# A change to a kernel

A Trainium2 kernel in Tile. Each change is traced through the code before it is run; then its result is given, and at the end why.

## The inputs

The reference program's inputs, by name, type and shape:

~~~text
x: float32 [64, 128, 256]
ctx_1024: float32 [64, 128, 256]
mask_BxS2_ik0: int32 [64, 128]
g_xattn: float32 [1]
g_ffn: float32 [1]
L0_xattn_Wq: float32 [256, 256]
L0_xattn_bq: float32 [256]
L0_xattn_Wk: float32 [256, 256]
L0_xattn_bk: float32 [256]
L0_xattn_Wv: float32 [256, 256]
L0_xattn_bv: float32 [256]
L0_ffn_Wg: float32 [8, 256]
L0_ffn_W1: float32 [8, 512, 256]
L0_ffn_W2: float32 [8, 256, 512]
L0_ffn_W3: float32 [8, 512, 256]
~~~

## The kernel

This version passes the check below. Parts that the changes do not touch are left out, as marked.

~~~python
import math
from contextlib import ExitStack
import concourse.bass as bass
import concourse.tile as tile
from concourse import bass_isa, mybir
from concourse._compat import with_exitstack
from concourse.masks import make_identity
F32 = mybir.dt.float32
F32R = mybir.dt.float32r
BF16 = mybir.dt.bfloat16
F16 = mybir.dt.float16
I32 = mybir.dt.int32
AF = mybir.ActivationFunctionType
ALU = mybir.AluOpType
AX = mybir.AxisListType
PSUM = bass.MemoryType.PSUM
DRAM = bass.MemoryType.DRAM
P = 128
B, S, D = 64, 128, 256
N = B * S
H, DH = 16, 16
E, HID = 8, 512
CAP = N // E
GB = 4
NG = B // GB
GT = GB * S
ROW = D + E
EPS = 1e-5
SCALE = 1.0 / math.sqrt(10.0)
LEAD_A, LEAD_S, LEAD_C = 12.0, 4.0, 2.0
RAMP_0, RAMP_A, RAMP_S, STEP_R, SHRINK_A = -5.0, 2.6, 0.3, 0.5, 0.0
LO_POOL, HI_DVE = (1, 2), (0, 1)
FAR = 16384.0
def share(part, n):
    return n * part[0] % part[1] < part[0]
@with_exitstack
def gated_xattn_moe_kernel(
# ... lines 38 to 54 left out
):
    nc = tc.nc
    cp = ctx.enter_context(tc.tile_pool(name="const", bufs=1))
    dram = ctx.enter_context(tc.tile_pool(name="dram", bufs=1, space=DRAM))
    table = dram.tile([N, ROW], F32, name="table")
    ident = cp.tile([P, P], F32, name="ident")
    make_identity(nc, ident)
    tg = cp.tile([P, 2], F32, name="tg")
    ones = cp.tile([P, P], F32, name="ones")
    nc.vector.memset(ones, 1.0)
    neg_half = cp.tile([P, GB], F32, name="neg_half")
    nc.vector.memset(neg_half, -0.5)
    scores = cp.tile([P, GT], F32, name="scores")
    wts = {}
    def load_expert(e):
        w1_sb = wp.tile([P, 2, HID], F32, name="w1_sb", tag="w1")
        w3_sb = wp.tile([P, 2, HID], F32, name="w3_sb", tag="w3")
        w2_sb = wp.tile([P, HID // P, D], F32, name="w2_sb", tag="w2")
        nc.sync.dma_start(out=w1_sb, in_=w1[e])
        nc.sync.dma_start(out=w3_sb, in_=w3[e])
        nc.sync.dma_start(out=w2_sb, in_=w2[e])
        wts[e] = (w1_sb, w3_sb, w2_sb)
    def split_expert(e):
        pairs = []
        for i, t in enumerate(wts.pop(e)):
            h = wp.tile(list(t.shape), F32R, name=f"wh{i}", tag=f"wh{i}")
            l = wp.tile(list(t.shape), F32R, name=f"wl{i}", tag=f"wl{i}")
            for c in range(2):
                cs = slice(c * t.shape[1] // 2, (c + 1) * t.shape[1] // 2)
                nc.scalar.copy(h[:, cs], t[:, cs])
                nc.gpsimd.tensor_tensor(l[:, cs], t[:, cs], h[:, cs].bitcast(F32), ALU.subtract)
            pairs.append((h, l))
        return pairs
    with ExitStack() as ph1:
        def pool(name, bufs, **kw):
            return ph1.enter_context(tc.tile_pool(name=name, bufs=bufs, **kw))
# ... lines 91 to 95 left out
        st0 = ph0.enter_context(tc.tile_pool(name="stage", bufs=1))
        x_ld, c_ld = {}, {}
        def load_group(g):
            x_g = xp.tile([P, GB, D], F32, name="x_g", tag="x_g")
            nc.sync.dma_start(
                out=x_g, in_=x[g * GT : (g + 1) * GT, :].rearrange("(t p) d -> p t d", p=P)
            )
            c_g = lp.tile([P, 2, GT], F32, name="c_g", tag="c_g")
            nc.sync.dma_start(out=c_g, in_=ctxT[g])
            x_ld[g], c_ld[g] = x_g, c_g
        mi = st0.tile([B, S], I32, name="mi")
        nc.sync.dma_start(out=mi, in_=mask.rearrange("o (b s) -> (o b) s", s=S))
        load_group(0)
        w_raw = st0.tile([P, 3, 2, D], F32, name="w_raw")
        for i in (1, 0, 2):
            nc.sync.dma_start(out=w_raw[:, i], in_=wqkv[:, i])
        b_raw = st0.tile([P, 3, 2], F32, name="b_raw")
        nc.sync.dma_start(out=b_raw, in_=biases)
        g_sb = c1.tile([P, 2], F32, name="g_sb")
        nc.sync.dma_start(out=g_sb, in_=gates.to_broadcast([P, 2]))
        mr = st0.tile([3 * NG, GT], I32, name="mr")
# ... lines 117 to 120 left out
        cst = c1.tile([3 * NG, 1], F32, name="cst")
        nc.sync.dma_start(out=cst, in_=consts)
        wg_sb = c1.tile([P, 2, E], F32, name="wg_sb")
        nc.sync.dma_start(out=wg_sb, in_=wg)
        nc.scalar.activation(tg, g_sb, AF.Tanh)
        def two(t, nm):
            h = c1.tile([P, 2, D], F32R, name=f"{nm}_h")
            l = c1.tile([P, 2, D], F32R, name=f"{nm}_l")
            nc.scalar.copy(h, t)
            nc.vector.tensor_tensor(l, t, h.bitcast(F32), ALU.subtract)
            return h, l
        wk_2 = two(w_raw[:, 1], "wk")
        neg_id = c1.tile([P, P], BF16, name="neg_id")
        nc.vector.tensor_scalar(neg_id, ident, -1.0, None, ALU.mult)
        id_bf = c1.tile([P, P], BF16, name="id_bf")
        nc.vector.tensor_copy(id_bf, ident)
        ones_w = c1.tile([3, GT], BF16, name="ones_w")
# ... lines 138 to 140 left out
        bp = c1.tile([P, 3, 2, 3], BF16, name="bp")
        rest = st0.tile([P, 3, 2], F32, name="rest")
# ... lines 143 to 146 left out
        b_parts = c1.tile([3, 3, D], BF16, name="b_parts")
        def bias_rows():
            b_ps = ps_mm.tile([3, 3, D], BF16, name="b_ps", tag="mm")
            for i in range(3):
                for c in range(2):
                    nc.tensor.transpose(b_ps[:, i, c * P : (c + 1) * P], bp[:, i, c, :], id_bf)
            nc.scalar.copy(b_parts, b_ps)
        wq_s = c1.tile([P, 2, D], F32, name="wq_s")
        nc.vector.tensor_scalar(wq_s, w_raw[:, 0], SCALE, None, ALU.mult)
        wv_f = st0.tile([P, 2, D], F32, name="wv_f")
        nc.vector.tensor_scalar(wv_f, w_raw[:, 2], tg[:, 0:1], None, ALU.mult)
        wv_2 = two(wv_f, "wv")
        mf = st0.tile([B, S], F32, name="mf")
        nc.vector.tensor_scalar(mf, mi, 0.0, None, ALU.not_equal)
        some = st0.tile([B, 1], F32, name="some")
        nc.vector.tensor_reduce(some, mf, AX.X, ALU.max)
        some_w = st0.tile([B, P], F32, name="some_w")
        nc.vector.tensor_copy(some_w, some.to_broadcast([B, P]))
        live_ps = ps_mm.tile([P, GT], F32, name="live_ps", tag="mm")
        nc.tensor.matmul(live_ps[:, :B], some_w, ident[:B, :B], start=True, stop=True)
        live = c1.tile([P, B], F32, name="live")
        nc.vector.tensor_copy(live, live_ps[:, :B])
        live_bf = c1.tile([3, B], BF16, name="live_bf")
        nc.vector.tensor_copy(live_bf, live[0:3, :])
        mb = st0.tile([3 * NG, GT], BF16, name="mb")
        nc.vector.tensor_scalar(mb, mr, 0.0, cst, ALU.is_equal, ALU.mult)
        mb_d = dram.tile([3, N], BF16, name="mb_d")
# ... lines 174 to 180 left out
        pp = pool("post", 2)
        pp1 = pool("post1", 1)
        sp = pool("small", 4)
        hp = pool("head", 3)
# ... lines 185 to 188 left out
        NR, MR, XR = 96, 99, 102
        NST = 4
        qst = [kp.tile([P, H, HT2], BF16, name=f"qst{i}") for i in range(NST)]
        kst = [kp.tile([P, H, HT2], BF16, name=f"kst{i}") for i in range(NST)]
        def layernorm(dst, src, keep=None):
            st = sp.tile([P, GB, 6], F32, name="st", tag="st")
            mv = sp.tile([P, GB, 2], F32, name="mv", tag="mv")
            for j in range(GB):
                nc.vector.bn_stats(st[:, j, :], src[:, j, :])
                nc.vector.bn_aggr(mv[:, j, :], st[:, j, :])
            nm = sp.tile([P, GB], F32, name="nm", tag="nm")
            nc.vector.tensor_scalar(nm, mv[:, :, 0], -1.0, None, ALU.mult)
            ve = sp.tile([P, GB], F32, name="ve", tag="ve")
            nc.vector.tensor_scalar(ve, mv[:, :, 1], EPS, None, ALU.add)
            rstd = sp.tile([P, GB], F32, name="rstd", tag="rstd")
            nc.gpsimd.tensor_tensor(rstd, ve, neg_half, ALU.pow)
            if keep is not None:
                nc.gpsimd.tensor_tensor(rstd, rstd, keep, ALU.mult)
            for j in range(GB):
                nc.gpsimd.tensor_scalar(
                    dst[:, j, :], src[:, j, :], nm[:, j : j + 1], rstd[:, j : j + 1],
                    ALU.add, ALU.mult,
                )
        def transpose_rows(dst, src, c):
            ps = ps_mm.tile([P, GT], F32, name="ps_tr", tag="mm")
            for j in range(GB):
                nc.tensor.transpose(
                    ps[:, j * P : (j + 1) * P], src[:, j, c * P : (c + 1) * P], ident
                )
            nc.scalar.copy(dst[:, c, :], ps)
        def three(ps, outs):
            for t in range(3):
                nc.scalar.copy(outs[t], ps)
                if t < 2:
                    nc.tensor.matmul(
                        ps, neg_id, outs[t], start=False, stop=True, skip_group_check=True
                    )
        vals, halves_q, halves_k, x1s = {}, {}, {}, {}
        def stage_a(g):
            box = {}
            def norm():
                if g + 1 < NG:
                    load_group(g + 1)
                xn = ap1.tile([P, GB, D], F32, name=f"xn{g}", tag="xn")
                layernorm(xn, x_ld[g], live[:, g * GB : (g + 1) * GB])
                box["xn"] = xn
                ch = cp2.tile([P, 2, GT], F32R, name=f"ch{g}", tag="ch")
                cl = cp2.tile([P, 2, GT], F32R, name=f"cl{g}", tag="cl")
                c_g = c_ld.pop(g)
                for c in range(2):
                    nc.vector.tensor_copy(ch[:, c], c_g[:, c])
                    nc.gpsimd.tensor_tensor(
                        cl[:, c], c_g[:, c], ch[:, c].bitcast(F32), ALU.subtract
                    )
                box["c"] = ch, cl
                box["xnT"] = ap1.tile([P, 2, GT], F32, name=f"xnT{g}", tag="xnT")
                box["q"] = qp1.tile([P, 3, 2, GT], BF16, name=f"q_parts{g}", tag="q_parts")
                box["k"] = qp1.tile([P, 3, 2, GT], BF16, name=f"k_parts{g}", tag="k_parts")
                box["qd"] = dram.tile([3, DH, H, GT], BF16, name=f"qd{g}")
                box["kd"] = dram.tile([3, DH, H, GT], BF16, name=f"kd{g}")
                va = vp.tile([P, GB, H, 3, DH + 1], BF16, name=f"va{g}", tag="va")
                nc.gpsimd.memset(va[:, :, :, 0, DH], 1.0)
                nc.gpsimd.memset(va[:, :, :, 1:3, DH], 0.0)
                vals[g] = va
            def turn(c):
                transpose_rows(box["xnT"], box["xn"], c)
            def query(c):
                ps = ps_mm.tile([P, GT], F32, name=f"pq{g}", tag="mm")
# ... lines 257 to 267 left out
            def key(c):
                ps = ps_mm.tile([P, GT], F32, name=f"pk{g}", tag="mm")
# ... lines 270 to 282 left out
            def value(jj):
                ps = ps_mm.tile([P, 2, D], F32, name=f"pv{g}", tag="mm")
# ... lines 285 to 289 left out
                for i in range(2):
                    tok = slice((2 * jj + i) * P, (2 * jj + i + 1) * P)
                    n = 0
                    for a, w in ((ch, wv_2[0]), (cl, wv_2[0]), (ch, wv_2[1])):
                        for cc in range(2):
                            nc.tensor.matmul(
                                ps[:, i], a[:, cc, tok], w[:, cc, :],
                                start=False, stop=(i == 1 and n == 5),
                            )
                            n += 1
                va = vals[g]
                v4 = ps.rearrange("p j (h d) -> p j h d", d=DH)
                for t in range(3):
                    out_t = va[:, 2 * jj : 2 * jj + 2, :, t, :DH]
                    nc.scalar.copy(out_t, v4)
                    if t < 2:
                        for i in range(2):
                            nc.tensor.matmul(
                                v4[:, i], neg_id, out_t[:, i], start=False, stop=True,
                                skip_group_check=True,
                            )
            def put(nm):
                for t in range(3):
                    nc.sync.dma_start(
                        out=box[nm + "d"][t].rearrange("(c d) h k -> (d h) c k", c=2),
                        in_=box[nm][:, t],
                    )
# ... lines 317 to 321 left out
        def stacks(hf, box):
            g = hf // 2
            tok = slice((hf % 2) * HT2, (hf % 2 + 1) * HT2)
            q, k = qst[hf % NST], kst[hf % NST]
            if hf < NST:
                for t in (q[NR:MR], k[MR:XR]):
                    nc.sync.dma_start(out=t.rearrange("r h k -> r (h k)"), in_=ones_row)
            r = 0
            for n in (3, 2, 1):
                nc.sync.dma_start(
                    out=k[r : r + DH * n], in_=box["kd"][0:n, :, :, tok],
                )
                nc.sync.dma_start(
                    out=q[r : r + DH * n],
                    in_=box["qd"][3 - n, :, :, tok].unsqueeze(0).to_broadcast([n, DH, H, HT2]),
                )
                r += DH * n
            nc.sync.dma_start(
                out=k[NR:MR],
                in_=mb_d[:, hf * HT2 : (hf + 1) * HT2].unsqueeze(1).to_broadcast([3, H, HT2]),
            )
            halves_q[hf], halves_k[hf] = q, k
        mx_of = {}
        def stage_s(b):
            hf, i2 = b // 2, b % 2
            tok = slice(i2 * P, (i2 + 1) * P)
            def bank(i):
                if i2 == 0 and i == 0:
                    mx_of[hf] = sp.tile([P, 2, H], F32, name=f"mx_{b}", tag="mx")
                q, k = halves_q[hf], halves_k[hf]
                sc = ps_s.tile([P, 4, P], F32, name=f"sc_{b}", tag="sc")
                for m in range(4):
                    h = 4 * i + m
                    nc.tensor.matmul(
                        sc[:, m, :], q[:MR, h, tok], k[:MR, h, tok], start=True, stop=True
                    )
                nc.vector.tensor_reduce(
                    mx_of[hf][:, i2, 4 * i : 4 * i + 4], sc, AX.X, ALU.max
                )
            def finish():
                mx = mx_of.pop(hf)
                nm = sp.tile([P, 2, 3, H], BF16, name=f"nmx_{b}", tag="nmx")
                neg = sp.tile([P, 2, H], F32, name=f"neg_{b}", tag="neg")
                nc.vector.tensor_scalar(nm[:, :, 0, :], mx, -1.0, None, ALU.mult)
                nc.vector.scalar_tensor_tensor(
                    neg, mx, -1.0, nm[:, :, 0, :], ALU.mult, ALU.subtract
                )
                nc.vector.tensor_copy(nm[:, :, 1, :], neg)
                nc.vector.tensor_tensor(nm[:, :, 2, :], neg, nm[:, :, 1, :], ALU.subtract)
                mt = ps_mm.tile([3 * H, 2, P], BF16, name=f"mt_{b}", tag="mm")
                for i in range(2):
                    nc.tensor.transpose(
                        mt[:, i, :], nm[:, i].rearrange("p t h -> p (t h)"), id_bf
                    )
                ms = sp.tile([3 * H, 2, P], BF16, name=f"ms_{b}", tag="ms")
                nc.scalar.copy(ms, mt)
                nc.sync.dma_start(out=halves_q[hf][MR:XR], in_=ms)
            ps = [lambda i=i: bank(i) for i in range(4)]
            if i2 == 1:
                ps.append(finish)
            return ps
        def stage_p(b):
            g, j = b // GB, b % GB
            hf, i2 = b // 2, b % 2
            tok = slice(i2 * P, (i2 + 1) * P)
            box = {}
            def score(i):
                if i == 0 and j == 0:
                    x1s[g] = pp.tile([P, GB, D], F32, name=f"x1_g_{b}", tag="x1_g")
                q, k = halves_q[hf], halves_k[hf]
                st = ps_t.tile([P, 4, P], F32, name=f"sct_{b}", tag="sct")
# ... lines 393 to 397 left out
                pf = hp.tile([P, 4, P], F32, name=f"pf_{b}", tag="pf")
                nc.scalar.activation(pf, st, AF.Exp)
                phi = hp.tile([P, 4, P], F16, name=f"phi_{b}", tag="phi")
# ... lines 401 to 404 left out
                plo = hp.tile([P, 4, P], F16, name=f"plo_{b}", tag="plo")
# ... lines 406 to 408 left out
            def weigh(i):
                if i % 2 == 0:
                    box["po"] = ps_o.tile([P, 8, 3, DH + 1], F32, name=f"po_{b}", tag="po")
                if i == 0:
                    box["at"] = hp.tile([P, H, DH], F32, name=f"at_{b}", tag="at")
# ... lines 414 to 421 left out
                if i % 2 == 1:
                    hs = slice(4 * i - 4, 4 * i + 4)
                    rs = sp.tile([P, 8, DH + 1], F32, name=f"rs_{b}", tag="rs")
# ... lines 425 to 427 left out
                    rden = sp.tile([P, 8], F32, name=f"rden_{b}", tag="rden")
                    nc.vector.reciprocal(rden, rs[:, :, DH])
                    nc.vector.tensor_tensor(
                        box["at"][:, hs, :], rs[:, :, :DH],
                        rden.unsqueeze(2).to_broadcast([P, 8, DH]), ALU.mult,
                    )
                if i == 3:
                    nc.gpsimd.tensor_tensor(
                        x1s[g][:, j, :], box["at"].rearrange("p h d -> p (h d)"),
                        x_ld[g][:, j, :], ALU.add,
                    )
            return score, weigh
        def stage_r(g):
            box = {}
            def norm():
                x_ld.pop(g)
                x1_g = x1s.pop(g)
                rows = slice(g * GT, (g + 1) * GT)
                nc.sync.dma_start(
                    out=out[rows, :].rearrange("(t p) d -> p t d", p=P), in_=x1_g
                )
                xn2 = pp1.tile([P, GB, D], F32, name=f"xn2_r{g}", tag="xn2")
                layernorm(xn2, x1_g)
                nc.sync.dma_start(
                    out=table[rows, 0:D].rearrange("(t p) d -> p t d", p=P), in_=xn2
                )
                box["xn2"] = xn2
                box["xn2T"] = pp1.tile([P, 2, GT], F32, name=f"xn2T_r{g}", tag="xn2T")
            def route():
                xn2T = box["xn2T"]
                ps = ps_mm.tile([E, GT], F32, name=f"ps_rt_r{g}", tag="mm")
                for cc in range(2):
                    nc.tensor.matmul(
                        ps, wg_sb[:, cc, :], xn2T[:, cc, :], start=(cc == 0), stop=(cc == 1)
                    )
                sg = pp1.tile([E, GT], F32, name=f"sg_r{g}", tag="sg")
                nc.scalar.copy(sg, ps)
                nc.sync.dma_start(out=scores[g * E : (g + 1) * E, :], in_=sg)
            return [
                norm, lambda: transpose_rows(box["xn2T"], box["xn2"], 0),
                lambda: transpose_rows(box["xn2T"], box["xn2"], 1), route,
            ]
        def start_a(g):
            return max(GB * g - LEAD_A + SHRINK_A * g, RAMP_0 + RAMP_A * g)
        def start_s(b):
            return b - min(LEAD_S, 2.1 + RAMP_S * b)
        todo = []
        for g in range(NG):
            pieces, bx = stage_a(g)
            k0, k1 = start_a(g), start_a(g + 1)
            for n, f in enumerate(pieces):
                todo.append((k0 + (k1 - k0) * n / len(pieces), f))
            for hf in (2 * g, 2 * g + 1):
                k = max(k1 - 0.01, start_s(2 * hf) - LEAD_C)
                assert k <= start_s(2 * hf)
                todo.append((k, lambda hf=hf, bx=bx: stacks(hf, bx)))
            for n, f in enumerate(stage_r(g)):
                todo.append((GB * (g + 1) + 0.3 + n * STEP_R, f))
        for b in range(B):
            for n, f in enumerate(stage_s(b)):
                todo.append((start_s(b) + 0.05 + 0.24 * n, f))
            score, weigh = stage_p(b)
            for i in range(4):
                todo.append((b + i / 4, lambda f=score, i=i: f(i)))
                todo.append((b + (i + 1) / 4 + 0.1, lambda f=weigh, i=i: f(i)))
        for _, f in sorted(todo, key=lambda t: t[0]):
            f()
    wp = ctx.enter_context(tc.tile_pool(name="ffn_w", bufs=2))
    lc = ctx.enter_context(tc.tile_pool(name="late", bufs=1))
    load_expert(0)
    tg_over_z = lc.tile([P, E], F32, name="tg_over_z")
    pos_t = lc.tile([P, E, NG, GB], F32, name="pos_t")
    it8 = lc.tile([P, E], BF16, name="it8")
    it128w = lc.tile([P, P, 16], BF16, name="it128w")
    tile0 = lc.tile([P, B], BF16, name="tile0")
    part = lc.tile([P, 1], F32, name="part")
    with tc.tile_pool(name="sel", bufs=1) as sl, tc.tile_pool(
        name="sel2", bufs=2
    ) as sl2, tc.tile_pool(name="ps_sel", bufs=1, space=PSUM) as ps_sel, tc.tile_pool(
        name="ps_cnt", bufs=2, space=PSUM
    ) as ps_cnt:
        same = sl.tile([P, P], F32, name="same")
        nc.sync.dma_start(out=same, in_=rows_of[:, 0:P])
        before = sl.tile([P, P], F32, name="before")
        nc.sync.dma_start(out=before, in_=rows_of[:, P : 2 * P])
        same_h = sl.tile([P, P], F16, name="same_h")
        nc.vector.tensor_copy(same_h, same)
        before_h = sl.tile([P, P], F16, name="before_h")
        nc.vector.tensor_copy(before_h, before)
        ones_k = sl.tile([P, GT], BF16, name="ones_k")
        nc.vector.memset(ones_k, 1.0)
        def count(thr):
            cmp = sl2.tile([P, GT], BF16, name="cmp", tag="cmp")
            own = sl2.tile([P, 1], F16, name="own", tag="own")
            nc.vector.tensor_scalar(
                cmp, scores, thr, 0.0, ALU.is_ge, ALU.add, accum_out=own
            )
            cnt = ps_cnt.tile([P, 1], F32, name="cnt", tag="cnt")
            nc.tensor.matmul(cnt, same_h, own, start=True, stop=True)
            return cnt
        zero = sl.tile([P, 1], F32, name="zero")
        nc.vector.memset(zero, 0.0)
        cnt = count(zero)
        low = sl.tile([P, 1], I32, name="low")
        nc.vector.tensor_scalar(low, cnt, CAP - 0.5, -1.0, ALU.is_lt, ALU.mult)
        cand = sl2.tile([P, 1], I32, name="cand", tag="cand")
        nc.vector.tensor_scalar(cand, low, 1 << 30, None, ALU.bitwise_xor)
        for bit in range(30, -1, -1):
            cnt = count(cand.bitcast(F32))
            back = sl2.tile([P, 1], I32, name="back", tag="back")
# ... lines 538 to 540 left out
            new = sl2.tile([P, 1], I32, name="cand", tag="cand")
# ... lines 542 to 546 left out
        top = sl.tile([P, 1], F32, name="top")
        nc.vector.tensor_reduce(top, scores, AX.X, ALU.max)
        top_ps = ps_sel.tile([1, P], F32, name="top_ps", tag="tiny")
        nc.tensor.transpose(top_ps, top, ident)
        top_e = sl.tile([1, E], F32, name="top_e")
# ... lines 552 to 554 left out
        top_w = sl.tile([1, NG, E], F32, name="top_w")
        nc.vector.tensor_scalar(
            top_w, top_e.unsqueeze(1).to_broadcast([1, NG, E]), -1.0, None, ALU.mult
        )
        neg_ps = ps_sel.tile([P, 1], F32, name="neg_ps", tag="tiny2")
        nc.tensor.matmul(
            neg_ps, top_w.rearrange("o g e -> o (g e)"), ones[0:1, 0:1], start=True, stop=True
        )
        neg_top = sl.tile([P, 1], F32, name="neg_top")
        nc.vector.tensor_copy(neg_top, neg_ps)
        ex = sl.tile([P, GT], F32, name="ex")
        nc.scalar.activation(ex, scores, AF.Exp, bias=neg_top)
        ex_ps = ps_sel.tile([P, GB, P], F32, name="ex_ps")
        for j in range(GB):
            nc.tensor.transpose(ex_ps[:, j, :], ex[:, j * P : (j + 1) * P], ident)
        ex_t = sl.tile([P, NG, GB, E], F32, name="ex_t")
        nc.scalar.copy(
            ex_t.rearrange("p g j e -> p j g e"), ex_ps.rearrange("p j (g e) -> p j g e", e=E)
        )
# ... lines 574 to 584 left out
        above = sl.tile([P, GT], F32, name="above")
        nc.vector.tensor_scalar(above, scores, thr, None, ALU.is_gt)
        on = sl.tile([P, GT], F32, name="on")
        nc.vector.tensor_scalar(on, scores, thr, None, ALU.is_equal)
        inc = sl.tile([P, 2, GT], F32, name="inc")
        nc.vector.tensor_tensor_scan(inc[:, 0], ones_k, above, 0.0, ALU.mult, ALU.add)
        nc.vector.tensor_tensor_scan(inc[:, 1], ones_k, on, 0.0, ALU.mult, ALU.add)
        tot = sl.tile([P, 2], F16, name="tot")
        nc.vector.tensor_copy(tot, inc[:, :, GT - 1])
        off_ps = ps_sel.tile([P, 3], F32, name="off_ps", tag="tiny")
        nc.tensor.matmul(off_ps[:, 0:2], before_h, tot, start=True, stop=True)
        nc.tensor.matmul(off_ps[:, 2:3], same_h, tot[:, 0:1], start=True, stop=True)
        off = sl.tile([P, 3], F32, name="off")
        nc.vector.tensor_scalar(off, off_ps, -1.0 - FAR, None, ALU.add)
        off_on = sl.tile([P, 1], F32, name="off_on")
        nc.vector.tensor_tensor(off_on, off_ps[:, 1:2], off[:, 2:3], ALU.add)
        pos = sl.tile([P, GT], F32, name="pos")
        nc.vector.scalar_tensor_tensor(
            inc[:, 0], inc[:, 0], off[:, 0:1], above, ALU.add, ALU.mult
        )
        nc.vector.scalar_tensor_tensor(
            inc[:, 1], inc[:, 1], off_on, on, ALU.add, ALU.mult
        )
        nc.vector.scalar_tensor_tensor(
            pos, inc[:, 0], FAR, inc[:, 1], ALU.add, ALU.add
        )
        pos_ps = ps_sel.tile([P, GB, P], F32, name="pos_ps")
        for j in range(GB):
            nc.tensor.transpose(pos_ps[:, j, :], pos[:, j * P : (j + 1) * P], ident)
        nc.scalar.copy(
            pos_t.rearrange("p e g j -> p j g e"), pos_ps.rearrange("p j (g e) -> p j g e", e=E)
        )
        own = sl.tile([P, 1], F32, name="own_z")
        nc.vector.scalar_tensor_tensor(
            ex, pos, CAP - 0.5, ex, ALU.is_lt, ALU.mult, accum_out=own
        )
        own_e = sl.tile([P, E], F32, name="own_e")
        nc.vector.tensor_scalar(own_e, same[:, 0:E], own, None, ALU.mult)
        z = ps_sel.tile([P, E], F32, name="z", tag="tiny2")
        nc.tensor.matmul(z, ones, own_e, start=True, stop=True)
        nc.vector.reciprocal(tg_over_z, z)
        nc.vector.tensor_scalar(tg_over_z, tg_over_z, tg[:, 1:2], None, ALU.mult)
    NT = CAP // P
    HT = NT // 2
    NH = HID // P
    HW = HT * P
    with tc.tile_pool(name="idx", bufs=2) as ip, tc.tile_pool(
        name="hot", bufs=2
    ) as op, tc.tile_pool(name="rows", bufs=2 * NT) as rp, tc.tile_pool(
        name="ffn", bufs=2
    ) as fp, tc.tile_pool(name="ybuf", bufs=4) as yp, tc.tile_pool(
        name="ps_idx", bufs=1, space=PSUM
    ) as ps_idx, tc.tile_pool(name="ps_x", bufs=1, space=PSUM) as ps_x, tc.tile_pool(
        name="ps_h", bufs=2, space=PSUM
    ) as ps_h, tc.tile_pool(name="ps_y", bufs=2, space=PSUM) as ps_y:
        def gather(e):
            pos_e = pos_t[:, e].rearrange("p g j -> p (g j)")
            pos_i = op.tile([P, B], I32, name="pos_i", tag="pos_i")
            nc.vector.tensor_copy(pos_i, pos_e)
            hi_i = op.tile([P, B], I32, name="hi_i", tag="hi_i")
            nc.vector.tensor_scalar(hi_i, pos_i, 7, None, ALU.logical_shift_right)
            lo_i = op.tile([P, B], I32, name="lo_i", tag="lo_i")
            nc.vector.tensor_scalar(lo_i, pos_i, P - 1, None, ALU.bitwise_and)
            hi = op.tile([P, B], BF16, name="hi", tag="hi")
            nc.vector.tensor_copy(hi, hi_i)
            lo = op.tile([P, B], BF16, name="lo", tag="lo")
            nc.vector.tensor_copy(lo, lo_i)
            hot_hi = op.tile([P, B, NT], BF16, name="hot_hi", tag="hot_hi")
            nc.vector.tensor_tensor(
                hot_hi,
                hi.unsqueeze(2).to_broadcast([P, B, NT]),
                it8.unsqueeze(1).to_broadcast([P, B, NT]),
                ALU.is_equal,
            )
            val = op.tile([P, B, 2, NT], BF16, name="val", tag="val")
            nc.vector.tensor_tensor(
                val[:, :, 0, :], hot_hi,
                tile0.unsqueeze(2).to_broadcast([P, B, NT]), ALU.mult,
            )
            nc.vector.tensor_scalar(val[:, :, 1, :], hot_hi, part, None, ALU.mult)
            ps = ps_idx.tile([P, 2 * NT], F32, name="ps_i", tag="idx")
            LB = 16
            for q in range(B // LB):
                hot = op.tile([P, P, LB], BF16, name="hot_lo", tag="hot_lo")
                nc.vector.tensor_tensor(
                    hot,
                    lo[:, LB * q : LB * (q + 1)].unsqueeze(1).to_broadcast([P, P, LB]),
                    it128w[:, :, :LB],
                    ALU.is_equal,
                )
                for t in range(LB):
                    b = LB * q + t
                    nc.tensor.matmul(
                        ps, hot[:, :, t], val[:, b].rearrange("p a h -> p (a h)"),
                        start=(b == 0), stop=(b == B - 1),
                    )
            both = ip.tile([P, 2 * NT], F32, name="both", tag="both")
            nc.vector.tensor_copy(both, ps)
            idx = ip.tile([P, NT], I32, name="idx", tag="idx")
            nc.vector.tensor_tensor(idx, both[:, :NT], both[:, NT:], ALU.add)
            rows = []
            for t in range(NT):
                row = rp.tile([P, ROW], F32, name="row", tag="row")
                nc.gpsimd.indirect_dma_start(
                    out=row, out_offset=None, in_=table,
                    in_offset=bass.IndirectOffsetOnAxis(ap=idx[:, t : t + 1], axis=0),
                )
                rows.append(row)
            return idx, rows
        def turn(rows, half):
            mine = rows[half * HT : (half + 1) * HT]
            xh = fp.tile([P, 2, HW], F32R, name="xh", tag="xh")
            xl = fp.tile([P, 2, HW], F32R, name="xl", tag="xl")
            for c in range(2):
                ps = ps_x.tile([P, HW], F32, name="ps_xt", tag="xt")
                for t in range(HT):
                    nc.tensor.transpose(
                        ps[:, t * P : (t + 1) * P], mine[t][:, c * P : (c + 1) * P], ident
                    )
                nc.scalar.copy(xh[:, c, :], ps)
                nc.vector.tensor_tensor(xl[:, c, :], ps, xh[:, c, :].bitcast(F32), ALU.subtract)
            return xh, xl
        def up(w, x2):
            (w1h, w1l), (w3h, w3l), _ = w
            xh, xl = x2
            hh = fp.tile([P, NH, HW], F32R, name="hh", tag="hh")
            hl = fp.tile([P, NH, HW], F32R, name="hl", tag="hl")
            for k in range(NH):
                ks = slice(k * P, (k + 1) * P)
                p1 = ps_h.tile([P, HW], F32, name="p1", tag="p1")
                p3 = ps_h.tile([P, HW], F32, name="p3", tag="p3")
                for ps, wh, wl in ((p1, w1h, w1l), (p3, w3h, w3l)):
                    n = 0
                    for a, b in ((wh, xh), (wl, xh), (wh, xl)):
                        for c in range(2):
                            nc.tensor.matmul(
                                ps, a[:, c, ks], b[:, c, :], start=(n == 0), stop=(n == 5)
                            )
                            n += 1
                act = fp.tile([P, HW], F32, name="act", tag="act")
                nc.scalar.activation(act, p1, AF.Silu)
                hf = fp.tile([P, HW], F32, name="hf", tag="hf")
                nc.vector.tensor_tensor(hf, act, p3, ALU.mult)
                nc.scalar.copy(hh[:, k, :], hf)
                nc.vector.tensor_tensor(hl[:, k, :], hf, hh[:, k, :].bitcast(F32), ALU.subtract)
            return hh, hl
        def down(e, half, idx, rows, w, h2):
            w2h, w2l = w[2]
            hh, hl = h2
            for t in range(HT):
                n = half * HT + t
                py = ps_y.tile([P, D], F32, name="py", tag="py")
                i = 0
                for a, b in ((hh, w2h), (hl, w2h), (hh, w2l)):
                    for k in range(NH):
                        nc.tensor.matmul(
                            py, a[:, k, t * P : (t + 1) * P], b[:, k, :],
                            start=(i == 0), stop=(i == 3 * NH - 1),
                        )
                        i += 1
                y = yp.tile([P, D], F32, name="y", tag="y")
                nc.vector.tensor_scalar(
                    y, py, rows[n][:, D + e : D + e + 1], tg_over_z[:, e : e + 1],
                    ALU.mult, ALU.mult,
                )
                nc.gpsimd.indirect_dma_start(
                    out=out,
                    out_offset=bass.IndirectOffsetOnAxis(ap=idx[:, n : n + 1], axis=0),
                    in_=y, in_offset=None, compute_op=ALU.add,
                )
        ready = gather(0)
        w = split_expert(0)
        pend = None
        for e in range(E):
            idx, rows = ready
            for half in range(2):
                x2 = turn(rows, half)
                h2 = up(w, x2)
                if half == 0 and e + 1 < E:
                    load_expert(e + 1)
                    ready = gather(e + 1)
                    wn = split_expert(e + 1)
                if pend is not None:
                    down(*pend)
                pend = (e, half, idx, rows, w, h2)
            if e + 1 < E:
                w = wn
        down(*pend)
def _consts(np, ml_dtypes):
    a = np.float32(-1e9).astype(ml_dtypes.bfloat16).astype(np.float32)
    b = np.float32(-1e9 - float(a)).astype(ml_dtypes.bfloat16).astype(np.float32)
    c = np.float32(-1e9 - float(a) - float(b))
    assert float(c) == float(c.astype(ml_dtypes.bfloat16))
    return np.repeat(np.float32([a, b, c]), NG)[:, None]
def _rows_of(np):
    p = np.arange(P)
    same = p[:, None] % E == p[None, :] % E
    before = same & (p[:, None] < p[None, :])
    return np.concatenate([same, before], axis=1).astype(np.float32)
def kernel(**inputs):
# ... lines 785 to 789 left out
    def halves(a):
        return a.reshape(*a.shape[:-2], a.shape[-2] // P, P, a.shape[-1]).swapaxes(-3, -2)
    def by_d(a):
        return a.reshape(*a.shape[:-1], H, DH).swapaxes(-1, -2).reshape(a.shape)
# ... lines 794 to 814 left out
    for name, a in given.items():
        a = np.ascontiguousarray(a)
        arrays[f"in_{name}"] = a
        args.append(
            nc.dram_tensor(
# ... lines 820 to 822 left out
    args.append(nc.dram_tensor("out_0", (N, D), F32, kind="ExternalOutput").ap())
# ... lines 824 to 828 left out
~~~

## The check

Each version is built for the chip and then run in the instruction-level simulator with its race detector on. The run must end, and the outputs must be finite and agree with the reference within bounds. A version can fail by a data race, a semaphore race, a deadlock, NaN or inf, wrong values, a read of memory that it has not written, or a refusal by the build. The simulator fills memory that was never written with NaN and refuses most reads of bytes that still belong to an earlier tile. Tile gives a tile its slot at its first write; tiles of one tag take their slots in the order in which the code first writes them, while other ready work may be reordered; a deadlock over slots is found when the kernel is built.

## Change 1, to the kernel above

~~~diff
--- before.py
+++ after.py
@@ -29,10 +29,30 @@
 SCALE = 1.0 / math.sqrt(10.0)
 LEAD_A, LEAD_S, LEAD_C = 12.0, 4.0, 2.0
 RAMP_0, RAMP_A, RAMP_S, STEP_R, SHRINK_A = -5.0, 2.6, 0.3, 0.5, 0.0
+NST = 4
+MS_DVE, SG_DVE, V3_DVE, X1_DVE = 0, 0, 0, 0
 LO_POOL, HI_DVE = (1, 2), (0, 1)
 FAR = 16384.0
 def share(part, n):
     return n * part[0] % part[1] < part[0]
+LEAD_A = 13.0
+LEAD_S = 4.0
+LEAD_C = 2.0
+RAMP_0 = -6.0
+RAMP_A = 2.3
+RAMP_S = 0.6
+STEP_R = 0.5
+SHRINK_A = 0.2
+LO_POOL = (1, 2)
+HI_DVE = (0, 1)
+MS_DVE = 0
+SG_DVE = 0
+V3_DVE = 0
+X1_DVE = 0
+NST = 4
+ps = (3, 2, 2, 1)
+head = 3
+vals = 3
 @with_exitstack
 def gated_xattn_moe_kernel(
     ctx: ExitStack,
@@ -74,15 +94,18 @@
         nc.sync.dma_start(out=w3_sb, in_=w3[e])
         nc.sync.dma_start(out=w2_sb, in_=w2[e])
         wts[e] = (w1_sb, w3_sb, w2_sb)
-    def split_expert(e):
-        pairs = []
+    def split_expert(e, eng):
+        pairs, first = [], True
         for i, t in enumerate(wts.pop(e)):
             h = wp.tile(list(t.shape), F32R, name=f"wh{i}", tag=f"wh{i}")
             l = wp.tile(list(t.shape), F32R, name=f"wl{i}", tag=f"wl{i}")
             for c in range(2):
                 cs = slice(c * t.shape[1] // 2, (c + 1) * t.shape[1] // 2)
                 nc.scalar.copy(h[:, cs], t[:, cs])
-                nc.gpsimd.tensor_tensor(l[:, cs], t[:, cs], h[:, cs].bitcast(F32), ALU.subtract)
+                op = eng.tensor_tensor(l[:, cs], t[:, cs], h[:, cs].bitcast(F32), ALU.subtract)
+                if first and e:
+                    tc.keep_in_program_order(op)
+                first = False
             pairs.append((h, l))
         return pairs
     with ExitStack() as ph1:
@@ -187,35 +210,34 @@
         ps_o = pool("ps_o", 1, space=PSUM)
         HT2 = 2 * P
         NR, MR, XR = 96, 99, 102
-        NST = 4
         qst = [kp.tile([P, H, HT2], BF16, name=f"qst{i}") for i in range(NST)]
         kst = [kp.tile([P, H, HT2], BF16, name=f"kst{i}") for i in range(NST)]
-        def layernorm(dst, src, keep=None):
+        def layernorm(dst, src, n, keep=None):
             st = sp.tile([P, GB, 6], F32, name="st", tag="st")
             mv = sp.tile([P, GB, 2], F32, name="mv", tag="mv")
-            for j in range(GB):
+            for j in range(n):
                 nc.vector.bn_stats(st[:, j, :], src[:, j, :])
                 nc.vector.bn_aggr(mv[:, j, :], st[:, j, :])
             nm = sp.tile([P, GB], F32, name="nm", tag="nm")
-            nc.vector.tensor_scalar(nm, mv[:, :, 0], -1.0, None, ALU.mult)
+            nc.vector.tensor_scalar(nm[:, :n], mv[:, :n, 0], -1.0, None, ALU.mult)
             ve = sp.tile([P, GB], F32, name="ve", tag="ve")
-            nc.vector.tensor_scalar(ve, mv[:, :, 1], EPS, None, ALU.add)
+            nc.vector.tensor_scalar(ve[:, :n], mv[:, :n, 1], EPS, None, ALU.add)
             rstd = sp.tile([P, GB], F32, name="rstd", tag="rstd")
-            nc.gpsimd.tensor_tensor(rstd, ve, neg_half, ALU.pow)
+            nc.gpsimd.tensor_tensor(rstd[:, :n], ve[:, :n], neg_half[:, :n], ALU.pow)
             if keep is not None:
                 nc.gpsimd.tensor_tensor(rstd, rstd, keep, ALU.mult)
-            for j in range(GB):
+            for j in range(n):
                 nc.gpsimd.tensor_scalar(
                     dst[:, j, :], src[:, j, :], nm[:, j : j + 1], rstd[:, j : j + 1],
                     ALU.add, ALU.mult,
                 )
-        def transpose_rows(dst, src, c):
+        def transpose_rows(dst, src, c, n=GB):
             ps = ps_mm.tile([P, GT], F32, name="ps_tr", tag="mm")
-            for j in range(GB):
+            for j in range(n):
                 nc.tensor.transpose(
                     ps[:, j * P : (j + 1) * P], src[:, j, c * P : (c + 1) * P], ident
                 )
-            nc.scalar.copy(dst[:, c, :], ps)
+            nc.scalar.copy(dst[:, c, : n * P], ps[:, : n * P])
         def three(ps, outs):
             for t in range(3):
                 nc.scalar.copy(outs[t], ps)
@@ -230,7 +252,7 @@
                 if g + 1 < NG:
                     load_group(g + 1)
                 xn = ap1.tile([P, GB, D], F32, name=f"xn{g}", tag="xn")
-                layernorm(xn, x_ld[g], live[:, g * GB : (g + 1) * GB])
+                layernorm(xn, x_ld[g], GB, live[:, g * GB : (g + 1) * GB])
                 box["xn"] = xn
                 ch = cp2.tile([P, 2, GT], F32R, name=f"ch{g}", tag="ch")
                 cl = cp2.tile([P, 2, GT], F32R, name=f"cl{g}", tag="cl")
@@ -301,7 +323,7 @@
                 v4 = ps.rearrange("p j (h d) -> p j h d", d=DH)
                 for t in range(3):
                     out_t = va[:, 2 * jj : 2 * jj + 2, :, t, :DH]
-                    nc.scalar.copy(out_t, v4)
+                    (nc.vector.tensor_copy if t == 2 and V3_DVE else nc.scalar.copy)(out_t, v4)
                     if t < 2:
                         for i in range(2):
                             nc.tensor.matmul(
@@ -374,7 +396,7 @@
                         mt[:, i, :], nm[:, i].rearrange("p t h -> p (t h)"), id_bf
                     )
                 ms = sp.tile([3 * H, 2, P], BF16, name=f"ms_{b}", tag="ms")
-                nc.scalar.copy(ms, mt)
+                (nc.vector.tensor_copy if MS_DVE else nc.scalar.copy)(ms, mt)
                 nc.sync.dma_start(out=halves_q[hf][MR:XR], in_=ms)
             ps = [lambda i=i: bank(i) for i in range(4)]
             if i2 == 1:
@@ -432,46 +454,57 @@
                         rden.unsqueeze(2).to_broadcast([P, 8, DH]), ALU.mult,
                     )
                 if i == 3:
-                    nc.gpsimd.tensor_tensor(
+                    (nc.vector if X1_DVE else nc.gpsimd).tensor_tensor(
                         x1s[g][:, j, :], box["at"].rearrange("p h d -> p (h d)"),
                         x_ld[g][:, j, :], ALU.add,
                     )
             return score, weigh
-        def stage_r(g):
+        r_box = {}
+        def stage_r(g, js):
             box = {}
+            n = len(js)
+            j0 = js[0]
+            cols = slice(0, n * P)
             def norm():
-                x_ld.pop(g)
-                x1_g = x1s.pop(g)
-                rows = slice(g * GT, (g + 1) * GT)
+                if j0 + n == GB:
+                    x_ld.pop(g)
+                x1_g = x1s[g][:, j0 : j0 + n, :]
+                rows = slice(g * GT + j0 * P, g * GT + (j0 + n) * P)
                 nc.sync.dma_start(
                     out=out[rows, :].rearrange("(t p) d -> p t d", p=P), in_=x1_g
                 )
-                xn2 = pp1.tile([P, GB, D], F32, name=f"xn2_r{g}", tag="xn2")
-                layernorm(xn2, x1_g)
+                if j0 == 0:
+                    r_box["xn2"] = pp1.tile([P, GB, D], F32, name=f"xn2_r{g}", tag="xn2")
+                    r_box["xn2T"] = pp1.tile([P, 2, GT], F32, name=f"xn2T_r{g}", tag="xn2T")
+                    r_box["sg"] = pp1.tile([E, GT], F32, name=f"sg_r{g}", tag="sg")
+                box["xn2"] = r_box["xn2"][:, j0 : j0 + n]
+                box["xn2T"] = r_box["xn2T"][:, :, j0 * P : (j0 + n) * P]
+                box["sg"] = r_box["sg"][:, j0 * P : (j0 + n) * P]
+                layernorm(box["xn2"], x1_g, n)
                 nc.sync.dma_start(
-                    out=table[rows, 0:D].rearrange("(t p) d -> p t d", p=P), in_=xn2
-                )
-                box["xn2"] = xn2
-                box["xn2T"] = pp1.tile([P, 2, GT], F32, name=f"xn2T_r{g}", tag="xn2T")
+                    out=table[rows, 0:D].rearrange("(t p) d -> p t d", p=P), in_=box["xn2"]
+                )
             def route():
-                xn2T = box["xn2T"]
                 ps = ps_mm.tile([E, GT], F32, name=f"ps_rt_r{g}", tag="mm")
                 for cc in range(2):
                     nc.tensor.matmul(
-                        ps, wg_sb[:, cc, :], xn2T[:, cc, :], start=(cc == 0), stop=(cc == 1)
-                    )
-                sg = pp1.tile([E, GT], F32, name=f"sg_r{g}", tag="sg")
-                nc.scalar.copy(sg, ps)
-                nc.sync.dma_start(out=scores[g * E : (g + 1) * E, :], in_=sg)
+                        ps[:, cols], wg_sb[:, cc, :], box["xn2T"][:, cc, :],
+                        start=(cc == 0), stop=(cc == 1),
+                    )
+                (nc.vector.tensor_copy if SG_DVE else nc.scalar.copy)(box["sg"], ps[:, cols])
+                nc.sync.dma_start(
+                    out=scores[g * E : (g + 1) * E, j0 * P : (j0 + n) * P], in_=box["sg"]
+                )
             return [
-                norm, lambda: transpose_rows(box["xn2T"], box["xn2"], 0),
-                lambda: transpose_rows(box["xn2T"], box["xn2"], 1), route,
+                norm, lambda: transpose_rows(box["xn2T"], box["xn2"], 0, n),
+                lambda: transpose_rows(box["xn2T"], box["xn2"], 1, n), route,
             ]
         def start_a(g):
             return max(GB * g - LEAD_A + SHRINK_A * g, RAMP_0 + RAMP_A * g)
         def start_s(b):
             return b - min(LEAD_S, 2.1 + RAMP_S * b)
         todo = []
+        k_r = 0.0
         for g in range(NG):
             pieces, bx = stage_a(g)
             k0, k1 = start_a(g), start_a(g + 1)
@@ -481,8 +514,11 @@
                 k = max(k1 - 0.01, start_s(2 * hf) - LEAD_C)
                 assert k <= start_s(2 * hf)
                 todo.append((k, lambda hf=hf, bx=bx: stacks(hf, bx)))
-            for n, f in enumerate(stage_r(g)):
-                todo.append((GB * (g + 1) + 0.3 + n * STEP_R, f))
+            for js in ([range(GB)] if g < NG - 1 else [(j,) for j in range(GB)]):
+                k_r = max(k_r, GB * g + js[-1] + 1.3)
+                for f in stage_r(g, list(js)):
+                    todo.append((k_r, f))
+                    k_r += STEP_R * len(js) / GB
         for b in range(B):
             for n, f in enumerate(stage_s(b)):
                 todo.append((start_s(b) + 0.05 + 0.24 * n, f))
@@ -506,7 +542,7 @@
     ) as sl2, tc.tile_pool(name="ps_sel", bufs=1, space=PSUM) as ps_sel, tc.tile_pool(
         name="ps_cnt", bufs=2, space=PSUM
     ) as ps_cnt:
-        same = sl.tile([P, P], F32, name="same")
+        same = lc.tile([P, P], F32, name="same")
         nc.sync.dma_start(out=same, in_=rows_of[:, 0:P])
         before = sl.tile([P, P], F32, name="before")
         nc.sync.dma_start(out=before, in_=rows_of[:, P : 2 * P])
@@ -562,7 +598,7 @@
         )
         neg_top = sl.tile([P, 1], F32, name="neg_top")
         nc.vector.tensor_copy(neg_top, neg_ps)
-        ex = sl.tile([P, GT], F32, name="ex")
+        ex = lc.tile([P, GT], F32, name="ex")
         nc.scalar.activation(ex, scores, AF.Exp, bias=neg_top)
         ex_ps = ps_sel.tile([P, GB, P], F32, name="ex_ps")
         for j in range(GB):
@@ -598,7 +634,7 @@
         nc.vector.tensor_scalar(off, off_ps, -1.0 - FAR, None, ALU.add)
         off_on = sl.tile([P, 1], F32, name="off_on")
         nc.vector.tensor_tensor(off_on, off_ps[:, 1:2], off[:, 2:3], ALU.add)
-        pos = sl.tile([P, GT], F32, name="pos")
+        pos = lc.tile([P, GT], F32, name="pos")
         nc.vector.scalar_tensor_tensor(
             inc[:, 0], inc[:, 0], off[:, 0:1], above, ALU.add, ALU.mult
         )
@@ -614,33 +650,26 @@
         nc.scalar.copy(
             pos_t.rearrange("p e g j -> p j g e"), pos_ps.rearrange("p j (g e) -> p j g e", e=E)
         )
-        own = sl.tile([P, 1], F32, name="own_z")
-        nc.vector.scalar_tensor_tensor(
-            ex, pos, CAP - 0.5, ex, ALU.is_lt, ALU.mult, accum_out=own
-        )
-        own_e = sl.tile([P, E], F32, name="own_e")
-        nc.vector.tensor_scalar(own_e, same[:, 0:E], own, None, ALU.mult)
-        z = ps_sel.tile([P, E], F32, name="z", tag="tiny2")
-        nc.tensor.matmul(z, ones, own_e, start=True, stop=True)
-        nc.vector.reciprocal(tg_over_z, z)
-        nc.vector.tensor_scalar(tg_over_z, tg_over_z, tg[:, 1:2], None, ALU.mult)
     NT = CAP // P
     HT = NT // 2
     NH = HID // P
     HW = HT * P
     with tc.tile_pool(name="idx", bufs=2) as ip, tc.tile_pool(
         name="hot", bufs=2
-    ) as op, tc.tile_pool(name="rows", bufs=2 * NT) as rp, tc.tile_pool(
+    ) as op, tc.tile_pool(name="hot_lo", bufs=4) as op4, tc.tile_pool(name="rows", bufs=2 * NT) as rp, tc.tile_pool(
         name="ffn", bufs=2
     ) as fp, tc.tile_pool(name="ybuf", bufs=4) as yp, tc.tile_pool(
         name="ps_idx", bufs=1, space=PSUM
     ) as ps_idx, tc.tile_pool(name="ps_x", bufs=1, space=PSUM) as ps_x, tc.tile_pool(
         name="ps_h", bufs=2, space=PSUM
     ) as ps_h, tc.tile_pool(name="ps_y", bufs=2, space=PSUM) as ps_y:
+        lists = {}
         def gather(e):
             pos_e = pos_t[:, e].rearrange("p g j -> p (g j)")
             pos_i = op.tile([P, B], I32, name="pos_i", tag="pos_i")
-            nc.vector.tensor_copy(pos_i, pos_e)
+            first = nc.vector.tensor_copy(pos_i, pos_e)
+            if e:
+                tc.keep_in_program_order(first)
             hi_i = op.tile([P, B], I32, name="hi_i", tag="hi_i")
             nc.vector.tensor_scalar(hi_i, pos_i, 7, None, ALU.logical_shift_right)
             lo_i = op.tile([P, B], I32, name="lo_i", tag="lo_i")
@@ -662,10 +691,11 @@
                 tile0.unsqueeze(2).to_broadcast([P, B, NT]), ALU.mult,
             )
             nc.vector.tensor_scalar(val[:, :, 1, :], hot_hi, part, None, ALU.mult)
+            yield
             ps = ps_idx.tile([P, 2 * NT], F32, name="ps_i", tag="idx")
             LB = 16
             for q in range(B // LB):
-                hot = op.tile([P, P, LB], BF16, name="hot_lo", tag="hot_lo")
+                hot = op4.tile([P, P, LB], BF16, name="hot_lo", tag="hot_lo")
                 nc.vector.tensor_tensor(
                     hot,
                     lo[:, LB * q : LB * (q + 1)].unsqueeze(1).to_broadcast([P, P, LB]),
@@ -678,6 +708,7 @@
                         ps, hot[:, :, t], val[:, b].rearrange("p a h -> p (a h)"),
                         start=(b == 0), stop=(b == B - 1),
                     )
+                yield
             both = ip.tile([P, 2 * NT], F32, name="both", tag="both")
             nc.vector.tensor_copy(both, ps)
             idx = ip.tile([P, NT], I32, name="idx", tag="idx")
@@ -690,7 +721,7 @@
                     in_offset=bass.IndirectOffsetOnAxis(ap=idx[:, t : t + 1], axis=0),
                 )
                 rows.append(row)
-            return idx, rows
+            lists[e] = idx, rows
         def turn(rows, half):
             mine = rows[half * HT : (half + 1) * HT]
             xh = fp.tile([P, 2, HW], F32R, name="xh", tag="xh")
@@ -704,7 +735,7 @@
                 nc.scalar.copy(xh[:, c, :], ps)
                 nc.vector.tensor_tensor(xl[:, c, :], ps, xh[:, c, :].bitcast(F32), ALU.subtract)
             return xh, xl
-        def up(w, x2):
+        def up(w, x2, beside=None):
             (w1h, w1l), (w3h, w3l), _ = w
             xh, xl = x2
             hh = fp.tile([P, NH, HW], F32R, name="hh", tag="hh")
@@ -727,6 +758,9 @@
                 nc.vector.tensor_tensor(hf, act, p3, ALU.mult)
                 nc.scalar.copy(hh[:, k, :], hf)
                 nc.vector.tensor_tensor(hl[:, k, :], hf, hh[:, k, :].bitcast(F32), ALU.subtract)
+                if beside is not None:
+                    for _ in range(2 if k in (0, NH - 1) else 1):
+                        next(beside, None)
             return hh, hl
         def down(e, half, idx, rows, w, h2):
             w2h, w2l = w[2]
@@ -747,23 +781,40 @@
                     y, py, rows[n][:, D + e : D + e + 1], tg_over_z[:, e : e + 1],
                     ALU.mult, ALU.mult,
                 )
-                nc.gpsimd.indirect_dma_start(
+                add = nc.gpsimd.indirect_dma_start(
                     out=out,
                     out_offset=bass.IndirectOffsetOnAxis(ap=idx[:, n : n + 1], axis=0),
                     in_=y, in_offset=None, compute_op=ALU.add,
                 )
-        ready = gather(0)
-        w = split_expert(0)
+                tc.declare_no_dep(
+                    add.ins, group=f"sums{e}", reason="different rows of one expert"
+                )
+                tc.add_to_no_dep_group(f"sums{e}", add.ins)
+        for _ in gather(0):
+            pass
+        own = lc.tile([P, 1], F32, name="own_z")
+        nc.vector.scalar_tensor_tensor(
+            ex, pos, CAP - 0.5, ex, ALU.is_lt, ALU.mult, accum_out=own
+        )
+        own_e = lc.tile([P, E], F32, name="own_e")
+        nc.vector.tensor_scalar(own_e, same[:, 0:E], own, None, ALU.mult)
+        z = ps_y.tile([P, D], F32, name="z", tag="py")[:, :E]
+        nc.tensor.matmul(z, ones, own_e, start=True, stop=True)
+        nc.vector.reciprocal(tg_over_z, z)
+        nc.vector.tensor_scalar(tg_over_z, tg_over_z, tg[:, 1:2], None, ALU.mult)
+        w = split_expert(0, nc.gpsimd)
         pend = None
         for e in range(E):
-            idx, rows = ready
+            idx, rows = lists.pop(e)
             for half in range(2):
                 x2 = turn(rows, half)
-                h2 = up(w, x2)
+                beside = None
                 if half == 0 and e + 1 < E:
                     load_expert(e + 1)
-                    ready = gather(e + 1)
-                    wn = split_expert(e + 1)
+                    beside = gather(e + 1)
+                h2 = up(w, x2, beside)
+                if beside is not None:
+                    wn = split_expert(e + 1, nc.vector)
                 if pend is not None:
                     down(*pend)
                 pend = (e, half, idx, rows, w, h2)
~~~

### Trace

1. Hunks in order.
 - Module constants: `NST`, four `*_DVE` flags, new leads and ramps, and names `ps`, `head`, `vals`.
 - `split_expert(e, eng)`: engine of the `l` subtract, plus `tc.keep_in_program_order`.
 - `layernorm`, `transpose_rows`: count `n`.
 - `V3_DVE`, `MS_DVE`, `X1_DVE`, `SG_DVE`: engine switches.
 - `stage_r(g, js)`: slices of `x1_g`, `xn2`, `xn2T`, `sg`, `scores`; running key `k_r`.
 - `same`, `ex`, `pos` move to pool `lc`; the `z` block moves after `gather(0)`, into tag `py`.
 - `hot_lo`: own pool, 4 buffers.
 - `gather` becomes a generator, advanced from `up`; results go to `lists`.
 - `down`: adds of one expert lose their mutual dependency.
 - - Main loop: split of e+1 moves to VectorE, still after `up`.

2. Names. Does module `ps` or `vals` leak in? `vals` is bound inside the kernel and every printed use of `ps` binds it locally first. `NST` now resolves to the module's 4, the removed value. All flags are 0, so those engines stay as before. `op` in `split_expert` is local and does not disturb the pool `op`.

3. Key of `stacks`. `start_s(b) = b - min(4, 2.1 + 0.6b)`: -2.1 at b=0, -1.7 at 1, -0.9 at 3, 0 at 4, 56 at 60. `start_a` gives -6, -3.7, -1.4, 0.9, 3.8, 8.0, and 54.2 at 16. The assert: g=0, -3.71 <= -2.1; g=1, -1.41 <= 0; g=15, 54.19 <= 56. Holds.

4. Can `stacks(hf)` overwrite `kst[hf % 4]` before the last `score` of hf-4 in program order? For hf=4 the key is max(0.89, 2) = 2, against `score(3)` of b=1 at 1.75. For hf=5 it is 4 against 3.75. For hf=31, max(54.19, 56) = 56 against b=55 at 55.75. Always at least 0.25 later, so the tracked order is right.

5. Does `finish` precede `score`? For b=1 it has key -1.7+1.01 = -0.69, before 0; for b=3, 0.11 before 2; from b=5, b-2.99 before b-1. `mx_of[hf]` is made at b even, i=0: hf 0 at -2.05, before b=1's first bank at -1.65. Two `mx` tiles live at once against 4 buffers.

6. Does the larger lead starve a slot? `x_g` of group 5 is loaded at 3.8 while group 0 is last read at 4.1: six live by key. The old keys had group 6 at 8 against group 1 at 8.1, also six. For `va`, group 4 at 3.8 gives five live, as old group 5 did. The buffer counts are in left-out lines. A blocked `va` write could hold an `mm` slot in `value`; with three buffers, `value(3)`, after 0.9, would need group 0's weighing, whose `finish(3)` is at 0.11, ahead in `mm` order. Group 4 would need `finish(7)` at 4.01, while its `norm` at 3.8 takes no `mm` slot; the piece order is left out. No cycle is printed.

7. `stage_r`. For g<15 `js` is 0..3; g=0 starts at 4.3, g=14 at 60.3 and leaves `k_r` at 62.3. Group 15 runs at 62.3, 62.8, 63.3, 64.3. Is `x1s[15][:, j]` written first? Writes are at 61.1, 62.1, 63.1, 64.1: yes each time. `x_ld.pop(15)` happens at 64.3, after the last read. Group 14's closures end at 61.8, before `r_box` is replaced; each call has its own `box` anyway.

8. Uninitialised columns for n=1? `mv[:, :1]`, `nm[:, :1]`, `ve[:, :1]`, `rstd[:, :1]` are written and only column 0 is read. `transpose_rows` fills and copies 128 columns; `route` multiplies and copies `cols` = 0:128. The four DMAs fill `scores[120:128]` columns 0..511. `keep` is used only with n=4.

9. The moved tail. `same`, `ex`, `pos` are read after pool `sel` closes; all three now live in `lc`, so the bytes are theirs. `own`, `own_e` are allocated in `lc`, and `z` in `ps_y`. `tg_over_z` is written before the first `down` reads it. PSUM: idx 1, xt 1, p1 and p3 4, py 2: 8 banks, and `z` adds none.

10. SBUF in the last phase: `ffn_w` 73,728; `late` about 11,000; `hot` 8,192; `hot_lo` 4 x 4,096 = 16,384; `rows` 16 x 1,056 = 16,896; `ffn` 57,344; `ybuf` 4,096; consts and idx about 3,500. About 191,000 bytes against roughly 212,992: fits.

11. Generator count. B/LB = 4, so five yields: one after `val`, four in the loop. `up` calls `next` 2+1+1+2 = 6 times: the sixth runs `both`, `idx`, the row gathers, and stores `lists[e+1]`. `lists.pop(1)` finds it, as does `lists.pop(7)`. The idx group stays open among other matmuls; two open groups harm each other only in one bank × quadrant, and `ps_i` has its own bank.

12. Slots against pinned order. Does `keep_in_program_order` close a cycle? The pinned split op writes `wl0` of e+1, in the slot of e-1, last read by `up(e-1, half 1)`, already emitted. It needs `w1` of e+1, whose slot is free after `split_expert(e-1)`. `wh2` and `wl2` do wait for `down(e-1, half 1)`, emitted later. By the time `gather(e+2)` pins `pos_i`, that `down` is emitted. Rows 4..7 of e+1 wait for the same `down`, whose py, y and adds need none of them. No cycle is seen.

13. VectorE subtract into F32R from SBUF operands: the same form as `two`, legal for memory and engine; it runs at all halves c=0,1.

14. Unordered adds. The Trainium skill's DMA page warns that an accumulating DMA beside another access of the same bytes loses writes. Do two in one group share a row? `pos` numbers tokens of one expert uniquely below 1024, and slot n takes its own 128 positions, so the eight adds hit distinct rows. Group names differ per e, so expert e+1, which may reselect a token, keeps its dependency on e, as does add 0 on the first `out` writes. Whether e+1 waits for all eight adds or only the last rests on builder lines not shown. `y` has four buffers and its reuse is still tracked.

15. Weighing. No certain fault appears. The riskiest access is the ungrouped overlap of expert e's adds with e+1's; the separate `group=f"sums{e}"` closes it, provided all members are waited for. Second is a slot cycle from the longer lead or the pins. The forecast is a pass, with a data race as the likeliest alternative.

Verdict before the run: it passes the check (chance of passing: 77 in 100).

### Result

The version passed the check.

## Why change 1 passed

A near version deadlocked:

~~~text
DeadlockException: Deadlock detected!
Tile xn2T_r15_10854 (needed by I-10867, InstTensorCopy from kernel.py::219) is waiting for a slot of tag 'xn2T' of pool 'post1' (bufs=1); all of that tag's slots are held by xn2T_r14_10737.
Tile xn2_r15_11081 (needed by I-11092, InstTensorScalarPtr from kernel.py::209) is waiting for a slot of tag 'xn2' of pool 'post1' (bufs=1); all of that tag's slots are held by xn2_r15_10964.
If the tiles on a line above must be live at the same time, raise bufs= for their tag or give some of them another tag.
  line 835, in kernel: with tile.TileContext(nc, schedule_with_timeline_sim=True) as tc:
~~~

From that version to this one (the hunks that bear on the fault; 15 others are left out):

~~~diff
--- before.py
+++ after.py
@@ -439,4 +460,5 @@
                     )
             return score, weigh
+        r_box = {}
         def stage_r(g, js):
             box = {}
@@ -452,23 +474,25 @@
                     out=out[rows, :].rearrange("(t p) d -> p t d", p=P), in_=x1_g
                 )
-                xn2 = pp1.tile([P, GB, D], F32, name=f"xn2_r{g}", tag="xn2")
-                box["xn2"] = xn2[:, :n]
+                if j0 == 0:
+                    r_box["xn2"] = pp1.tile([P, GB, D], F32, name=f"xn2_r{g}", tag="xn2")
+                    r_box["xn2T"] = pp1.tile([P, 2, GT], F32, name=f"xn2T_r{g}", tag="xn2T")
+                    r_box["sg"] = pp1.tile([E, GT], F32, name=f"sg_r{g}", tag="sg")
+                box["xn2"] = r_box["xn2"][:, j0 : j0 + n]
+                box["xn2T"] = r_box["xn2T"][:, :, j0 * P : (j0 + n) * P]
+                box["sg"] = r_box["sg"][:, j0 * P : (j0 + n) * P]
                 layernorm(box["xn2"], x1_g, n)
                 nc.sync.dma_start(
                     out=table[rows, 0:D].rearrange("(t p) d -> p t d", p=P), in_=box["xn2"]
                 )
-                box["xn2T"] = pp1.tile([P, 2, GT], F32, name=f"xn2T_r{g}", tag="xn2T")
             def route():
-                xn2T = box["xn2T"]
                 ps = ps_mm.tile([E, GT], F32, name=f"ps_rt_r{g}", tag="mm")
                 for cc in range(2):
                     nc.tensor.matmul(
-                        ps[:, cols], wg_sb[:, cc, :], xn2T[:, cc, cols],
+                        ps[:, cols], wg_sb[:, cc, :], box["xn2T"][:, cc, :],
                         start=(cc == 0), stop=(cc == 1),
                     )
-                sg = pp1.tile([E, GT], F32, name=f"sg_r{g}", tag="sg")
-                (nc.vector.tensor_copy if SG_DVE else nc.scalar.copy)(sg[:, cols], ps[:, cols])
+                (nc.vector.tensor_copy if SG_DVE else nc.scalar.copy)(box["sg"], ps[:, cols])
                 nc.sync.dma_start(
-                    out=scores[g * E : (g + 1) * E, j0 * P : (j0 + n) * P], in_=sg[:, cols]
+                    out=scores[g * E : (g + 1) * E, j0 * P : (j0 + n) * P], in_=box["sg"]
                 )
             return [
@@ -481,4 +505,5 @@
             return b - min(LEAD_S, 2.1 + RAMP_S * b)
         todo = []
+        k_r = 0.0
         for g in range(NG):
             pieces, bx = stage_a(g)
@@ -491,6 +516,8 @@
                 todo.append((k, lambda hf=hf, bx=bx: stacks(hf, bx)))
             for js in ([range(GB)] if g < NG - 1 else [(j,) for j in range(GB)]):
-                for n, f in enumerate(stage_r(g, list(js))):
-                    todo.append((GB * g + js[-1] + 1.3 + n * STEP_R * len(js) / GB, f))
+                k_r = max(k_r, GB * g + js[-1] + 1.3)
+                for f in stage_r(g, list(js)):
+                    todo.append((k_r, f))
+                    k_r += STEP_R * len(js) / GB
         for b in range(B):
             for n, f in enumerate(stage_s(b)):
~~~

The place that could most easily break is the hand-over from group 14 to group 15 in `stage_r`. Pool `post1` has one buffer (`pp1 = pool("post1", 1)`), and tiles of one tag take slots in written order. That rule comes from the check's text; the message reports only which tile waits for a slot and which tile holds it.

In the near version each piece's key was `GB * g + js[-1] + 1.3 + n * STEP_R * len(js) / GB`. Group 14 ran at 60.3, 60.8, 61.3 and 61.8. Group 15's first row tile ran at 61.3, 61.425, 61.55 and 61.675. The copy into `xn2T_r15_10854` at 61.425 therefore came before group 14's `route` at 61.8, the last reader of `xn2T_r14_10737`. The message names that pair. The second line, `xn2_r15_11081` behind `xn2_r15_10964`, is likely the queue behind it, since the near version made a new `xn2` for each j.

`k_r = max(k_r, GB * g + js[-1] + 1.3)`, with `k_r` advanced after every piece, starts group 15 at 62.3. Group 14's `route` stays at 61.8. `r_box`, filled only `if j0 == 0`, gives group 15 one tile of each `post1` tag, so its four parts do not compete for the `post1` slots. `r_box` alone, with the old keys, would still first write the new `xn2T` at 61.425 (not run). The deadlock was found at build, so nothing reached a chip.

The trace in hindsight. Step 7 decided it: group 15 at 62.3, 62.8, 63.3 and 64.3, and "Group 14's closures end at 61.8". These recount correctly. It used them to clear the rebinding of `r_box` and did not name the single `post1` slot, so the real risk was closed by the right numbers but not stated. The pass settles the doubts of steps 6 and 12 over slot cycles for this build, and that of step 14 over expert e+1's adds only as far as the simulator's race detector sees. Step 6 leaned on left-out buffer counts and piece order. Step 14 leaned on how the builder treats a group's members.

To carry over. When a change splits a group's work into parts on a sorted schedule and a tag has one buffer, list the keys where the last whole group meets the first part, and check that the old tile's last reader comes before the new tile's first write.
